# Aggregate: one-hot building eight tiles ahead instead of sixteen, key refills released by half round, owner indices loaded eight at a time

A Trainium2 kernel in raw Bass, reviewed for correctness before it was run.

## The reference

~~~python
import numpy as np
import jax
import jax.numpy as jnp
def _softmax(x, axis=-1):
    return jax.nn.softmax(x, axis=axis)
def _gelu(x):
    return jax.nn.gelu(x, approximate=True)
def _silu(x):
    return jax.nn.silu(x)
def _sigmoid(x):
    return jax.nn.sigmoid(x)
def _layernorm(x, axis=-1, eps=1e-05):
    m = jnp.mean(x, axis=axis, keepdims=True)
    v = jnp.var(x, axis=axis, keepdims=True)
    return (x - m) / jnp.sqrt(v + eps)
def _scatter_add(tgt, idx, src, axis=0):
    return tgt.at[idx].add(src)
def _segment_sum(src, seg, n):
    return jax.ops.segment_sum(src, seg, n)
kernel_name = 'mk_gnn_ffn_d2_gnn_r32_519d69'
def setup_inputs(seed: int=0):
    np.random.seed(seed)
    _w = jnp.asarray
    def _rec_inputs():
        import jax
        import jax.numpy as jnp
        _gk = jax.random.key(seed)
        x = -0.0002117 + 1 * jax.random.normal(jax.random.fold_in(_gk, 1), (3125, 256), jnp.float32)
        src = jax.random.randint(jax.random.fold_in(_gk, 2), (50000,), 0, 3125, jnp.int32)
        dst = jnp.minimum((3125 * jax.random.uniform(jax.random.fold_in(_gk, 3), (50000,)) ** 2.0).astype(jnp.int32), 99999)
        _o = jnp.argsort(dst, stable=True)
        src = src[_o]
        dst = dst[_o]
        edge_weight = jax.random.uniform(jax.random.fold_in(_gk, 13), (50000,), jnp.float32, 0.0, 1)
        return (x, src, dst, edge_weight)
    x, src, dst, edge_weight = _rec_inputs()
    def _L0_gnn_setup():
        import jax, jax.numpy as jnp
        import numpy as np
        N_NODES = 3125
        N_EDGES = 100000
        IN_C = 256
        OUT_C = 256
        key = jax.random.key(seed)
        k1, k2, k3, k4, k5 = jax.random.split(key, 5)
        limit = float(np.sqrt(6.0 / (IN_C + OUT_C)))
        W = jax.random.uniform(k2, (IN_C, OUT_C), jnp.float32, -limit, limit)
        return {'x': jax.random.normal(k1, (N_NODES, IN_C), jnp.float32), 'W': W, 'bias': jnp.zeros((OUT_C,), jnp.float32), 'edge_row': jax.random.randint(k3, (N_EDGES,), 0, N_NODES, jnp.int32), 'edge_col': jax.random.randint(k4, (N_EDGES,), 0, N_NODES, jnp.int32), 'edge_val': jax.random.uniform(k5, (N_EDGES,), jnp.float32)}
    _L0_gnn_all = _L0_gnn_setup()
    _L0_gnn_in = {k: v for k, v in _L0_gnn_all.items() if k in ('W', 'bias')}
    del _L0_gnn_all
    def _L0_ffn_setup():
        import jax, jax.numpy as jnp
        import numpy as np
        NUM_EXPERTS = 8
        TOP_K = 2
        B, S, D = (8, 256, 256)
        def _moe(tokens, router_w, w1, b1, w2, b2):
            N = tokens.shape[0]
            E = router_w.shape[0]
            logits = tokens.astype(jnp.float32) @ router_w.astype(jnp.float32).T
            probs = jax.nn.softmax(logits, axis=-1)
            rw, re = jax.lax.top_k(probs, TOP_K)
            if TOP_K > 1:
                rw = rw / jnp.maximum(rw.sum(-1, keepdims=True), 1e-12)
            rw = rw.astype(tokens.dtype)
            combine = jnp.zeros((N, E), tokens.dtype).at[jnp.arange(N)[:, None], re].set(rw)
            out = tokens
            for e in range(E):
                h = jax.nn.gelu(tokens @ w1[e] + b1[e], approximate=False)
                y = h @ w2[e] + b2[e]
                out = out + combine[:, e:e + 1] * y
            return out
        key = jax.random.key(seed)
        ks = jax.random.split(key, 4)
        scale = 1.0 / np.sqrt(D).astype(np.float32)
        return {'input_embeddings': jax.random.normal(ks[0], (B, S, D), jnp.float32), 'router_w': jax.random.normal(ks[1], (NUM_EXPERTS, D), jnp.float32) * scale, 'w1': jax.random.normal(ks[2], (NUM_EXPERTS, D, D), jnp.float32) * scale, 'b1': jnp.zeros((NUM_EXPERTS, D), jnp.float32), 'w2': jax.random.normal(ks[3], (NUM_EXPERTS, D, D), jnp.float32) * scale, 'b2': jnp.zeros((NUM_EXPERTS, D), jnp.float32)}
    _L0_ffn_all = _L0_ffn_setup()
    _L0_ffn_in = {k: v for k, v in _L0_ffn_all.items() if k in ('router_w', 'w1', 'b1', 'w2', 'b2')}
    del _L0_ffn_all
    def _L1_gnn_setup():
        import jax, jax.numpy as jnp
        import numpy as np
        N_NODES = 3125
        D = 256
        N_LAYERS = 3
        N_EDGES = 100000
        BN_EPS = 1e-05
        def _bn_train(x, gamma, beta):
            m = jnp.mean(x, axis=0)
            v = jnp.var(x, axis=0)
            return gamma * (x - m) * jax.lax.rsqrt(v + BN_EPS) + beta
        key = jax.random.key(seed)
        ks = jax.random.split(key, 16)
        s = 1.0 / np.sqrt(D)
        inp = {'x': jax.random.normal(ks[0], (N_NODES, D), dtype=jnp.float32), 'edge_index': jax.random.randint(ks[1], (2, N_EDGES), 0, N_NODES, dtype=jnp.int64 if jax.config.jax_enable_x64 else jnp.int32), 'edge_weight': jax.random.uniform(ks[2], (N_EDGES,), dtype=jnp.float32), 'W_in': jax.random.uniform(ks[3], (D, D), jnp.float32, -s, s), 'b_in': jax.random.uniform(ks[4], (D,), jnp.float32, -s, s), 'W1': jax.random.uniform(ks[5], (N_LAYERS, D, D), jnp.float32, -s, s), 'b1': jax.random.uniform(ks[6], (N_LAYERS, D), jnp.float32, -s, s), 'g1': jnp.ones((N_LAYERS, D), jnp.float32), 'be1': jnp.zeros((N_LAYERS, D), jnp.float32), 'W2': jax.random.uniform(ks[7], (N_LAYERS, D, D), jnp.float32, -s, s), 'b2': jax.random.uniform(ks[8], (N_LAYERS, D), jnp.float32, -s, s), 'g_out': jnp.ones((N_LAYERS, D), jnp.float32), 'b_out': jnp.zeros((N_LAYERS, D), jnp.float32)}
        return inp
    _L1_gnn_all = _L1_gnn_setup()
    _L1_gnn_in = {k: v for k, v in _L1_gnn_all.items() if k in ('W_in', 'b_in', 'W1', 'b1', 'g1', 'be1', 'W2', 'b2', 'g_out', 'b_out')}
    del _L1_gnn_all
    def _L1_ffn_setup():
        import jax, jax.numpy as jnp
        import numpy as np
        B, S, D, F, E, K = (8, 64, 256, 1024, 8, 2)
        key = jax.random.key(seed)
        ks = jax.random.split(key, 10)
        s = 0.02
        return {'x': jax.random.normal(ks[0], (B, S, D), dtype=jnp.float32), 'Wr': jax.random.normal(ks[1], (D, E), dtype=jnp.float32) * s, 'W1s': jax.random.normal(ks[2], (D, F), dtype=jnp.float32) * s, 'b1s': jnp.zeros((F,), dtype=jnp.float32), 'W2s': jax.random.normal(ks[3], (F, D), dtype=jnp.float32) * s, 'b2s': jnp.zeros((D,), dtype=jnp.float32), 'W1p': jax.random.normal(ks[4], (E, D, F), dtype=jnp.float32) * s, 'b1p': jnp.zeros((E, F), dtype=jnp.float32), 'W2p': jax.random.normal(ks[5], (E, F, D), dtype=jnp.float32) * s, 'b2p': jnp.zeros((E, D), dtype=jnp.float32)}
    _L1_ffn_all = _L1_ffn_setup()
    _L1_ffn_in = {k: v for k, v in _L1_ffn_all.items() if k in ('Wr', 'W1s', 'b1s', 'W2s', 'b2s', 'W1p', 'b1p', 'W2p', 'b2p')}
    del _L1_ffn_all
    return {'x': x, 'src': src, 'dst': dst, 'edge_weight': edge_weight, 'L0_gnn_W': _L0_gnn_in['W'], 'L0_gnn_bias': _L0_gnn_in['bias'], 'L0_ffn_router_w': _L0_ffn_in['router_w'], 'L0_ffn_w1': _L0_ffn_in['w1'], 'L0_ffn_b1': _L0_ffn_in['b1'], 'L0_ffn_w2': _L0_ffn_in['w2'], 'L0_ffn_b2': _L0_ffn_in['b2'], 'L1_gnn_W_in': _L1_gnn_in['W_in'], 'L1_gnn_b_in': _L1_gnn_in['b_in'], 'L1_gnn_W1': _L1_gnn_in['W1'], 'L1_gnn_b1': _L1_gnn_in['b1'], 'L1_gnn_g1': _L1_gnn_in['g1'], 'L1_gnn_be1': _L1_gnn_in['be1'], 'L1_gnn_W2': _L1_gnn_in['W2'], 'L1_gnn_b2': _L1_gnn_in['b2'], 'L1_gnn_g_out': _L1_gnn_in['g_out'], 'L1_gnn_b_out': _L1_gnn_in['b_out'], 'L1_ffn_Wr': _L1_ffn_in['Wr'], 'L1_ffn_W1s': _L1_ffn_in['W1s'], 'L1_ffn_b1s': _L1_ffn_in['b1s'], 'L1_ffn_W2s': _L1_ffn_in['W2s'], 'L1_ffn_b2s': _L1_ffn_in['b2s'], 'L1_ffn_W1p': _L1_ffn_in['W1p'], 'L1_ffn_b1p': _L1_ffn_in['b1p'], 'L1_ffn_W2p': _L1_ffn_in['W2p'], 'L1_ffn_b2p': _L1_ffn_in['b2p']}
def reference(x, src, dst, edge_weight, L0_gnn_W, L0_gnn_bias, L0_ffn_router_w, L0_ffn_w1, L0_ffn_b1, L0_ffn_w2, L0_ffn_b2, L1_gnn_W_in, L1_gnn_b_in, L1_gnn_W1, L1_gnn_b1, L1_gnn_g1, L1_gnn_be1, L1_gnn_W2, L1_gnn_b2, L1_gnn_g_out, L1_gnn_b_out, L1_ffn_Wr, L1_ffn_W1s, L1_ffn_b1s, L1_ffn_W2s, L1_ffn_b2s, L1_ffn_W1p, L1_ffn_b1p, L1_ffn_W2p, L1_ffn_b2p):
    import jax
    import jax.numpy as jnp
    def _L0_gnn_ref(x, W, bias, edge_row, edge_col, edge_val):
        import jax, jax.numpy as jnp
        import numpy as np
        N_NODES = 3125
        N_EDGES = 100000
        IN_C = 256
        OUT_C = 256
        h = x @ W
        msgs = h[edge_col] * edge_val[:, None]
        agg = jax.ops.segment_sum(msgs, edge_row, num_segments=N_NODES)
        return agg + bias
    def _L0_ffn_ref(input_embeddings, router_w, w1, b1, w2, b2):
        import jax, jax.numpy as jnp
        import numpy as np
        NUM_EXPERTS = 8
        TOP_K = 2
        B, S, D = (8, 256, 256)
        def _moe(tokens, router_w, w1, b1, w2, b2):
            N = tokens.shape[0]
            E = router_w.shape[0]
            logits = tokens.astype(jnp.float32) @ router_w.astype(jnp.float32).T
            probs = jax.nn.softmax(logits, axis=-1)
            rw, re = jax.lax.top_k(probs, TOP_K)
            if TOP_K > 1:
                rw = rw / jnp.maximum(rw.sum(-1, keepdims=True), 1e-12)
            rw = rw.astype(tokens.dtype)
            combine = jnp.zeros((N, E), tokens.dtype).at[jnp.arange(N)[:, None], re].set(rw)
            out = tokens
            for e in range(E):
                h = jax.nn.gelu(tokens @ w1[e] + b1[e], approximate=False)
                y = h @ w2[e] + b2[e]
                out = out + combine[:, e:e + 1] * y
            return out
        b, s, d = input_embeddings.shape
        tokens = input_embeddings.reshape(b * s, d)
        return _moe(tokens, router_w, w1, b1, w2, b2).reshape(b, s, d)
    def _L1_gnn_ref(x, edge_index, edge_weight, W_in, b_in, W1, b1, g1, be1, W2, b2, g_out, b_out):
        import jax, jax.numpy as jnp
        import numpy as np
        N_NODES = 3125
        D = 256
        N_LAYERS = 3
        N_EDGES = 100000
        BN_EPS = 1e-05
        def _bn_train(x, gamma, beta):
            m = jnp.mean(x, axis=0)
            v = jnp.var(x, axis=0)
            return gamma * (x - m) * jax.lax.rsqrt(v + BN_EPS) + beta
        row, col = (edge_index[0], edge_index[1])
        h = x @ W_in + b_in
        for l in range(N_LAYERS):
            msgs = edge_weight[:, None] * h[col]
            pooled = jax.ops.segment_sum(msgs, row, num_segments=N_NODES) + h
            hid = jax.nn.relu(_bn_train(pooled @ W1[l] + b1[l], g1[l], be1[l]))
            rep = hid @ W2[l] + b2[l]
            h = jax.nn.relu(_bn_train(rep, g_out[l], b_out[l]))
        return h
    def _L1_ffn_ref(x, Wr, W1s, b1s, W2s, b2s, W1p, b1p, W2p, b2p):
        import jax, jax.numpy as jnp
        import numpy as np
        B, S, D, F, E, K = (8, 64, 256, 1024, 8, 2)
        gelu = lambda t: jax.nn.gelu(t, approximate=False)
        shared = gelu(x @ W1s + b1s) @ W2s + b2s
        rw = jax.nn.softmax(x @ Wr, axis=-1)
        topw, topi = jax.lax.top_k(rw, K)
        topw = topw / jnp.sum(topw, axis=-1, keepdims=True)
        mask = jnp.sum(jax.nn.one_hot(topi, E, dtype=topw.dtype) * topw[..., None], axis=-2)
        h = gelu(jnp.einsum('bsd,edf->bsef', x, W1p) + b1p)
        priv = jnp.einsum('bsef,efd->bsed', h, W2p) + b2p
        routed = jnp.einsum('bsed,bse->bsd', priv, mask)
        return shared + routed
    edge_index = jnp.stack([src, dst])
    x = x + _L0_gnn_ref(_layernorm(x, axis=-1), L0_gnn_W, L0_gnn_bias, src, dst, edge_weight)
    x = x + _L0_ffn_ref(_layernorm(x, axis=-1)[None], L0_ffn_router_w, L0_ffn_w1, L0_ffn_b1, L0_ffn_w2, L0_ffn_b2)[0]
    x = x + _L1_gnn_ref(_layernorm(x, axis=-1), edge_index, edge_weight, L1_gnn_W_in, L1_gnn_b_in, L1_gnn_W1, L1_gnn_b1, L1_gnn_g1, L1_gnn_be1, L1_gnn_W2, L1_gnn_b2, L1_gnn_g_out, L1_gnn_b_out)
    x = x + _L1_ffn_ref(_layernorm(x, axis=-1)[None], L1_ffn_Wr, L1_ffn_W1s, L1_ffn_b1s, L1_ffn_W2s, L1_ffn_b2s, L1_ffn_W1p, L1_ffn_b1p, L1_ffn_W2p, L1_ffn_b2p)[0]
    return x
_drawn_inputs = setup_inputs
def setup_inputs(seed=0):
    import zlib
    import numpy as np
    out = dict(_drawn_inputs(seed))
    spreads = {'L0_gnn_bias': (0.0, 0.1),
     'L0_ffn_b1': (0.0, 0.5),
     'L0_ffn_b2': (0.0, 0.345),
     'L1_gnn_g1': (1.0, 0.2),
     'L1_gnn_be1': (0.0, 0.1),
     'L1_gnn_g_out': (1.0, 0.2),
     'L1_gnn_b_out': (0.0, 0.1),
     'L1_ffn_b1s': (0.0, 0.8),
     'L1_ffn_b2s': (0.0, 0.296),
     'L1_ffn_b1p': (0.0, 0.8),
     'L1_ffn_b2p': (0.0, 0.403)}
    factors = {'L1_gnn_b_in': 2.944, 'L1_gnn_b1': 8.0, 'L1_gnn_b2': 8.0}
    for name, (base, spread) in spreads.items():
        noise = np.random.default_rng([zlib.crc32(name.encode()), seed]).standard_normal(out[name].shape)
        drawn = base * np.exp(spread * noise) if base else spread * noise
        out[name] = jnp.asarray(drawn.astype(out[name].dtype))
    for name, factor in factors.items():
        out[name] = (out[name] * factor).astype(out[name].dtype)
    return out
~~~

## The kernel before

This version passed the check below.

Parts that the change does not touch are left out, as marked.

~~~python
import concourse.bass as bass
from concourse import mybir
from contextlib import ExitStack, contextmanager
fp32 = mybir.dt.float32
int32 = mybir.dt.int32
ALU = mybir.AluOpType
ACT = mybir.ActivationFunctionType
AXIS = mybir.AxisListType
N = 3125
D = 256
P = 125
NT = N // P
KD = D // 128
E = 50000
EJ = E // P
TOP = 2
NX = 8
SLOT = 128
EDGE_TILES = (E + NT * (SLOT - 1)) // SLOT
ROUND = 16
EDGE_PAD = -(-EDGE_TILES // ROUND) * ROUND
BANKS = 8
MOE_TILES = (TOP * N + NX * (SLOT - 1)) // SLOT
SHARED_TILES = -(-N // SLOT)
LN_EPS = 1e-5
BN_EPS = 1e-5
U = 5
CH = 500
CHUNKS = [(s, min(CH, N - s)) for s in range(0, N, CH)]
class Program:
    def __init__(self, nc, ctx):
        self.nc, self.ctx = nc, ctx
        self.own_sems, self.used_sems = [], []
        self.pool_sems = [self.sem(f"arrived{k}") for k in range(ROUND)]
        self.pool_count = [0] * ROUND
    def sb(self, name, shape, dt=fp32, ctx=None):
        return (ctx or self.ctx).enter_context(self.nc.sbuf_tensor(name, shape, dt))
    def arrivals(self, n, total):
        taken = [Arrival(self.pool_sems[k], self.pool_count[k]) for k in range(n)]
        for k in range(n):
            self.pool_count[k] += total[k] if isinstance(total, list) else total
        return taken
    def sem(self, name, ctx=None):
        handle = (ctx or self.ctx).enter_context(self.nc.semaphore(name))
        if ctx is not None:
            self.own_sems.append(handle.num)
        return handle
    @contextmanager
    def block(self):
# ... lines 50 to 96 left out
def slot_buffers(pg, ctx, tag, B):
    sb = lambda n, s, d=fp32: pg.sb(f"{tag}_{n}", s, d, ctx)
    return {"before": sb("before", [P, B]), "total": sb("total", [P, B]),
            "ti": sb("ti", [128, B], int32), "tf": sb("tf", [128, B + 1]), "zero": sb("zero", [128, B]),
            "start": sb("start", [128, B]), "base": sb("base", [P, B]),
# ... lines 102 to 112 left out
class Norm:
    def __init__(self, pg, ctx, tag, use, weight=None, dram=None, features=None, logits=None):
# ... lines 115 to 122 left out
        self.xt = sb("xn_t", [128, U, KD, P])
        self.rows = sb("rows", [P, U, D]) if use == "rows" else None
        self.s_stat, self.s_var, self.s_std = sem("stat"), sem("var"), sem("std")
        self.s_xn, self.s_ring, self.s_tr, self.s_xt = sem("xn"), sem("ring"), sem("tr"), sem("xt")
# ... lines 127 to 129 left out
    def vector(self, dve, x_ready=None):
# ... lines 131 to 137 left out
        with dve.Fori(0, NT) as j:
            nc.vector.bn_stats(self.st[:, bass.ds(j, 1), :], pg.X[:, bass.ds(j, 1), :]).then_inc(self.s_stat, 1)
        dve.wait_ge(self.s_stat, NT)
        st = self.st
# ... lines 142 to 151 left out
        with dve.Fori(0, NT // U) as i:
            for s in range(U):
                j = i * U + s
                nc.vector.tensor_scalar(pg.XN[:, bass.ds(j, 1), :], pg.X[:, bass.ds(j, 1), :],
                                        self.mean[:, bass.ds(j, 1)], self.rstd[:, bass.ds(j, 1)],
                                        ALU.subtract, ALU.mult).then_inc(self.s_xn, 1)
            for s in range(U):
                j = i * U + s
                dve.wait_ge(self.s_tr, U + 1 + j)
                if self.use != "features":
                    dve.wait_ge(self.s_mm, j + 1)
                out = (self.features[:, :, bass.ds(j * P, P)] if self.use == "features"
                       else self.xt[:, s, :, :])
                nc.vector.tensor_copy(out, self.t_psum(s)).then_inc(self.s_xt, 1)
            if self.use == "router":
                for s in range(U):
                    j = i * U + s
                    dve.wait_ge(self.s_mm, U + 1 + j)
                    nc.vector.tensor_copy(self.logits[:, bass.ds(j, 1), :],
                                          pg.ps[0:P, s:s + 1, 256:256 + NX]).then_inc(self.s_out, 1)
    def t_psum(self, s):
        return self.pg.ps[:, s, 0:256].rearrange("p (k q) -> p k q", k=KD)[:, :, 0:P]
    def scalar(self, act):
        nc, pg = self.pg.nc, self.pg
# ... lines 176 to 181 left out
        with act.Fori(0, NT // U) as i:
            for s in range(U):
                j = i * U + s
                act.wait_ge(self.s_xn, j + 1)
                act.wait_ge(self.s_tr, i * U + U)
                nc.scalar.copy(self.ring[:, s:s + 1, :], pg.XN[:, bass.ds(j, 1), :]).then_inc(self.s_ring, 1)
            if self.use == "rows":
                for s in range(U):
# ... lines 190 to 193 left out
                for s in range(U):
                    j = i * U + s
                    act.wait_ge(self.s_out, U + 1 + j)
                    act.dma_start(self.dram[bass.ds(j * P, P), :], self.rows[:, s, :]).then_inc(self.s_st[s], 16)
        if self.use == "rows":
            for s in range(U):
                act.wait_ge(self.s_st[s], 16 * (NT // U) + 16)
    def tensor(self, pe, w_ready=None):
# ... lines 202 to 217 left out
        def product(i, s):
            pe.wait_ge(self.s_xt, U + 1 + i * U + s)
            width = NX if self.use == "router" else D
            for k in range(KD):
                last = nc.tensor.matmul(pg.ps[0:P, s, 256:256 + width], self.xt[:, s, k, :],
# ... lines 223 to 230 left out
def stage_prepare(pg, x, src, dst, edge_weight, w_l0, bias_l0):
    nc = pg.nc
    with ExitStack() as ctx:
# ... lines 234 to 242 left out
        W = sb("w_l0_gnn", [128, KD, D])
# ... lines 244 to 257 left out
        CLEARS = 2
        with pg.block() as block:
            @block.sync
            def _(sp):
                sp.dma_start(src_i[:], src.rearrange("(p j) -> p j", p=P)).then_inc(ld_edge, 16)
                sp.dma_start(dst_i[:], dst.rearrange("(p j) -> p j", p=P)).then_inc(ld_edge, 16)
                sp.dma_start(slot_f[:], edge_weight.rearrange("(p j) -> p j", p=P)).then_inc(ld_edge, 16)
                sp.dma_start(pg.X[:], x.rearrange("(j p) d -> p j d", p=P)).then_inc(ld_x, 16)
                load_weight_chunks(sp, W[:], w_l0, ld_w)
                sp.dma_start(bias[:], bias_l0.partition_broadcast(P)).then_inc(ld_w, 16)
                sp.wait_ge(zeroed, 1)
                for rows, n in ((pg.XS0, MOE_TILES), (pg.XS1, SHARED_TILES + MOE_TILES)):
                    sp.dma_start(rows.rearrange("(t p) d -> p t d", p=128),
                                 zero[:, 0:D].unsqueeze(1).to_broadcast([128, n, D])).then_inc(cleared, 16)
                sp.wait_ge(rows_ok, 1)
                with sp.Fori(0, EJ // 16) as i:
                    for h in range(2):
                        for k in range(8):
                            scat[8 * h + k].wait(sp, 16 * i)
                        cols = bass.ds(i * 16 + 8 * h, 8)
                        sp.dma_start(pay_st[:, h, :, :], pay[:, cols, :]).then_inc(staged[h], 16)
                        sp.dma_start(idx_st[:, h, :], slot_i[:, cols]).then_inc(staged[h], 16)
                for k in range(16):
                    scat[k].wait(sp, 16 * (EJ // 16))
                sp.dma_start(pg.slots[:].rearrange("p c f -> p (c f)"),
                             pg.pay_dram.rearrange("(p c) f -> p (c f)", p=128)).then_inc(s_back, 16)
                sp.wait_ge(s_back, 16)
            @block.gpsimd
            def _(pool):
                pg.clear_used(pool)
                step = Chain(pool, s_pool)
                g = nc.gpsimd
                step(g.memset(zero[:], 0.0))
                pool.sem_inc(zeroed, 1)
                f = {"allow_small_or_imprecise_dtypes": True}
                step(g.iota(pg.col[:], [[1, 128]], base=0, channel_multiplier=0, **f))
                step(g.iota(pg.tiles[:], [[1, EDGE_PAD]], base=0, channel_multiplier=0, **f))
                step(g.iota(pg.part[:], [[1, 1]], base=0, channel_multiplier=1, **f))
                step(g.iota(iota_b[:], [[1, NT]], base=0, channel_multiplier=0, **f))
                step(g.iota(pg.prio[:], [[-1, NX]], base=NX, channel_multiplier=0, **f))
                step(g.memset(pg.ones[:], 1.0))
                pool.sem_inc(s_const, 1)
                piece = 128 // 16
                for k in range(16):
                    rows = slice(k * piece * EDGE_PAD, (k + 1) * piece * EDGE_PAD)
                    pool.dma_start(pg.pay_dram[rows, :].rearrange("(p c) f -> p (c f)", p=piece),
                                   zero[k * piece:(k + 1) * piece, :]).then_inc(wiped[k].sem, 16)
                for k in range(16):
                    wiped[k].wait(pool, 16)
                pool.wait_ge(cleared, 16 * CLEARS)
                with pool.Fori(0, EJ // 16) as i:
                    for h in range(2):
                        pool.wait_ge(staged[h], 32 * i + 32)
                        pool.sem_inc(s_tick, 1)
                        for k in range(8):
                            g.indirect_dma_start(
                                pg.pay_dram, bass.IndirectOffsetOnAxis(ap=idx_st[:, h, k:k + 1], axis=0),
                                pay_st[:, h, k, :], None).then_inc(scat[8 * h + k].sem, 16)
            @block.vector
            def _(dve):
                step = Chain(dve, s_ch)
                v = nc.vector
                dve.wait_ge(s_const, 1)
                step(v.tensor_scalar(pg.ident[:], pg.col[:], pg.part[:, 0:1], None, ALU.is_equal))
                v.tensor_scalar(pg.tri[:], pg.col[:], pg.part[:, 0:1], None, ALU.is_gt).then_inc(tri_ok, 1)
                dve.wait_ge(ld_edge, 48)
                step(v.tensor_copy(src_f[:], src_i[:]))
                step(v.tensor_copy(pay[:, :, 2], dst_i[:]))
                step(v.tensor_copy(pay[:, :, 1], slot_f[:]))
                step(v.memset(pay[:, :, 3], 0.0))
                step(v.tensor_scalar(blk[:], src_f[:], float(P), None, ALU.is_ge))
                for b in range(2, NT):
                    step(v.scalar_tensor_tensor(blk[:], src_f[:], float(P * b), blk[:], ALU.is_ge, ALU.add))
                step(v.scalar_tensor_tensor(pay[:, :, 0], blk[:], -float(P), src_f[:], ALU.mult, ALU.add))
                step(v.tensor_tensor(oh[:], blk[:].unsqueeze(1).to_broadcast([P, NT, EJ]),
                                     iota_b[:].unsqueeze(2).to_broadcast([P, NT, EJ]), ALU.is_equal))
                bucket_slots(nc, step, dve, oh[:], cum[:], EJ, NT, buf, tot_ready, tot_done, slot_f[:])
                step(v.tensor_copy(slot_i[:], slot_f[:]))
                step(v.tensor_scalar(low_i[:], slot_i[:], SLOT - 1, None, ALU.bitwise_and))
                step(v.tensor_scalar(slot_i[:], slot_i[:], 7, None, ALU.arith_shift_right))
                step(v.tensor_copy(slot_f[:], slot_i[:]))
                step(v.tensor_copy(row_f[:], low_i[:]))
                step(v.scalar_tensor_tensor(row_f[:], row_f[:], float(EDGE_PAD), slot_f[:], ALU.mult, ALU.add))
                step(v.tensor_copy(slot_i[:], row_f[:]))
                dve.sem_inc(rows_ok, 1)
                owner_table(nc, step, pg.tiles, buf["start"], NT, EDGE_PAD, owner[:])
                step(v.tensor_scalar(pg.owner_n[:], owner[:], float(P), None, ALU.mult))
                step(v.tensor_copy(pg.owner_t[:], owner[:]))
                norm.vector(dve, (ld_x, 16))
                dve.wait_ge(ld_w, 32)
                step(v.tensor_tensor(pg.X[:], pg.X[:], bias[:].unsqueeze(1).to_broadcast([P, NT, D]), ALU.add))
            @block.tensor
            def _(pe):
                pe.wait_ge(s_const, 1)
                pe.wait_ge(tri_ok, 1)
                bucket_totals(nc, pe, pg, buf, NT, tot_ready, tot_done)
                norm.tensor(pe, (ld_w, 32))
            @block.scalar
            def _(act):
                norm.scalar(act)
class Aggregate:
    def __init__(self, pg, ctx, tag, by, acc):
        self.pg, self.by, self.acc = pg, by, acc
        sb = lambda n, s, d=fp32: pg.sb(f"{tag}_{n}", s, d, ctx)
        sem = lambda n: pg.sem(f"{tag}_{n}", ctx)
        self.G = sb("gathered", [128, ROUND, D])
        self.S = sb("onehot", [128, ROUND, P])
        self.key = sb("key", [128, ROUND, 2])
        self.idx = sb("idx", [128, ROUND], int32)
        self.s_got = pg.arrivals(ROUND, 16 * (EDGE_PAD // ROUND))
        self.s_key, self.s_hot, self.s_mm, self.s_acc, self.s_tick = (
            sem(n) for n in ("key", "hot", "mm", "acc", "tick"))
    def scalar(self, act):
        nc = self.pg.nc
        with act.Fori(0, EDGE_PAD // ROUND) as i:
            for h in range(2):
                for k in range(8 * h, 8 * h + 8):
                    self.s_got[k].wait(act, 16 * i)
                act.wait_ge(self.s_hot, ROUND * i + ROUND)
                cols = bass.ds(i * ROUND + 8 * h, 8)
                half = slice(8 * h, 8 * h + 8)
                nc.scalar.copy(self.idx[:, half], self.pg.slots[:, cols, 2])
                nc.scalar.copy(self.key[:, half, :], self.pg.slots[:, cols, 0:2]).then_inc(self.s_key, 1)
    def gpsimd(self, pool):
        nc = self.pg.nc
        self.pg.clear_used(pool)
        with pool.Fori(0, EDGE_PAD // ROUND) as i:
            for h in range(2):
                pool.wait_ge(self.s_key, 2 * i + h + 1)
                pool.wait_ge(self.s_mm, ROUND * i + 8 * (h + 1))
                pool.sem_inc(self.s_tick, 1)
                for k in range(8 * h, 8 * h + 8):
                    nc.gpsimd.indirect_dma_start(
                        self.G[:, k, :], None, self.pg.H,
                        bass.IndirectOffsetOnAxis(ap=self.idx[:, k:k + 1], axis=0)).then_inc(self.s_got[k].sem, 16)
    def target(self, k):
        b = k % BANKS
        if self.by == "node":
            return self.pg.ps[0:P, b, 0:D]
        return self.pg.ps[:, b, 0:KD * P].rearrange("p (k q) -> p k q", k=KD)
    def tensor(self, pe):
        nc = self.pg.nc
        pe.sem_inc(self.s_mm, ROUND)
        with pe.Fori(0, EDGE_PAD // ROUND) as i:
            for k in range(ROUND):
                self.s_got[k].wait(pe, 16 * i + 16)
                pe.wait_ge(self.s_hot, ROUND * i + ROUND + k + 1)
                pe.wait_ge(self.s_acc, ROUND * i + k + 1)
                out = self.target(k)
                if self.by == "node":
                    last = nc.tensor.matmul(out, self.S[:, k, :], self.G[:, k, :], start=True, stop=True)
                else:
                    for c in range(KD):
                        last = nc.tensor.matmul(out[:, c, :], self.G[:, k, c * 128:(c + 1) * 128],
                                                self.S[:, k, :], start=True, stop=True)
                last.then_inc(self.s_mm, 1)
    def onehot(self, dve, i, k):
        if k % 8 == 0:
            dve.wait_ge(self.s_key, 2 * i + k // 8 + 1)
        dve.wait_ge(self.s_mm, ROUND * i + k + 1)
        self.pg.nc.vector.tensor_scalar(self.S[:, k, :], self.pg.col[:, 0:P], self.key[:, k, 0:1],
                                        self.key[:, k, 1:2], ALU.is_equal, ALU.mult).then_inc(self.s_hot, 1)
    def add(self, dve, i, k):
        nc, t = self.pg.nc, ROUND * i + k
        table = self.pg.owner_t if self.by == "node" else self.pg.owner_n
        own = nc.vector.value_load(table[0:1, bass.ds(t, 1)], min_val=0,
                                   max_val=NT - 1 if self.by == "node" else N - P)
        dve.wait_ge(self.s_mm, ROUND + t + 1)
        dve.wait_ge(self.s_acc, BANKS + t)
        if self.by == "node":
            a, p = self.acc[:, bass.ds(own, 1), :], self.target(k).unsqueeze(1)
        else:
            a, p = self.acc[:, :, bass.ds(own, P)], self.target(k)
        nc.vector.tensor_tensor(a, a, p, ALU.add).then_inc(self.s_acc, 1)
    def vector(self, dve):
        dve.sem_inc(self.s_hot, ROUND)
        dve.sem_inc(self.s_acc, BANKS)
        for k in range(ROUND):
            self.onehot(dve, 0, k)
        last = EDGE_PAD // ROUND - 1
        with dve.Fori(0, last) as i:
            for k in range(ROUND):
                self.add(dve, i, k)
                self.onehot(dve, i + 1, k)
        for k in range(ROUND):
            self.add(dve, last, k)
def stage_aggregate_nodes(pg):
    nc = pg.nc
    with ExitStack() as ctx:
        agg = Aggregate(pg, ctx, "agg0", "node", pg.X)
        with pg.block() as block:
            block.scalar(agg.scalar)
            block.gpsimd(agg.gpsimd)
            block.tensor(agg.tensor)
            block.vector(agg.vector)
def rolled(eng, first, end, unroll, body):
    n = (end - first) // unroll
    if n > 1:
        with eng.Fori(0, n) as i:
            for u in range(unroll):
                body(i * unroll + (first + u), (first + u) % unroll)
    else:
        n = 0
    for t in range(first + n * unroll, end):
        body(t, t % unroll)
class Experts:
    def __init__(self, pg, ctx, tag, F, shared, XS, YS):
        self.pg, self.tag, self.F, self.FK, self.shared, self.XS, self.YS = pg, tag, F, F // 128, shared, XS, YS
        self.T = shared + MOE_TILES
        self.NE = NX + (1 if shared else 0)
        sb = lambda n, s, d=fp32: pg.sb(f"{tag}_{n}", s, d, ctx)
        self.W1 = sb("w1", [128, self.NE, KD, F])
        self.W2 = sb("w2", [128, self.NE, self.FK, D])
        self.b1 = sb("b1", [128, self.NE, self.FK])
        self.b2 = sb("b2", [128, self.NE, D])
        self.wr = sb("wr", [128, KD, NX])
        self.slot_i = sb("slot_i", [P, TOP * NT], int32)
        self.gate = sb("gate", [P, TOP, NT])
        self.owner = sb("owner", [1, self.T], int32)
        self.s_w = pg.sem(f"{tag}_weights")
        self.loads = 16 * (KD + 2 + 2 * NX + (4 if shared else 0))
    def load(self, eng, dst, src):
        with self.pg.nc.allow_non_contiguous_dma(reason="a few vectors, one value a partition"):
            eng.dma_start(dst, src).then_inc(self.s_w, 16)
    def load_weights(self, eng, wr, w1, b1, w2, b2, shared=None):
        for k in range(KD):
            self.load(eng, self.wr[:, k, :], wr(k))
        self.load(eng, self.b1[:, 0:NX, :], b1.rearrange("e (k p) -> p e k", p=128))
        self.load(eng, self.b2[:, 0:NX, :], b2.partition_broadcast(128))
        for e in range(NX):
            self.load(eng, self.W1[:, e, :, :], w1[e].rearrange("(k p) f -> p k f", p=128))
            self.load(eng, self.W2[:, e, :, :], w2[e].rearrange("(k p) f -> p k f", p=128))
        if shared:
            v1, c1, v2, c2 = shared
            self.load(eng, self.W1[:, NX, :, :], v1.rearrange("(k p) f -> p k f", p=128))
            self.load(eng, self.W2[:, NX, :, :], v2.rearrange("(k p) f -> p k f", p=128))
            self.load(eng, self.b1[:, NX, :], c1.rearrange("(k p) -> p k", p=128))
            self.load(eng, self.b2[:, NX, :], c2.partition_broadcast(128))
def stage_route(pg, ex, keep_x=None, load=None):
    nc = pg.nc
    B, J = NX, TOP * NT
    with ExitStack() as ctx:
        sb = lambda n, s, d=fp32: pg.sb(f"{ex.tag}_{n}", s, d, ctx)
        sem = lambda n: pg.sem(f"{ex.tag}_{n}", ctx)
        logit, prob = sb("logit", [P, NT, NX]), sb("prob", [P, NT, NX])
        cand = sb("cand", [P, NT, NX])
        top, best = sb("top", [P, TOP, NT]), sb("best", [P, NT])
        oh, cum = sb("oh", [P, B, J]), sb("cum", [P, B, J])
        slot_f, own = sb("slot_f", [P, J]), sb("own", [1, ex.T])
        buf = slot_buffers(pg, ctx, ex.tag, B)
        s_ch, s_log, s_exp, tot_ready, tot_done, s_kept = (
            sem(n) for n in ("route_chain", "logits", "exp", "tot_ready", "tot_done", "kept"))
        norm = Norm(pg, ctx, ex.tag, "router", weight=ex.wr, logits=logit)
        with pg.block() as block:
            @block.sync
            def _(sp):
                if keep_x is not None:
                    sp.dma_start(keep_x.rearrange("(j p) d -> p j d", p=P), pg.X[:]).then_inc(s_kept, 16)
                if load:
                    load(sp)
                if keep_x is not None:
                    sp.wait_ge(s_kept, 16)
            @block.gpsimd
            def _(pool):
                pg.clear_used(pool)
            @block.tensor
            def _(pe):
                norm.tensor(pe, (ex.s_w, ex.loads))
                bucket_totals(nc, pe, pg, buf, B, tot_ready, tot_done)
            @block.scalar
            def _(act):
                norm.scalar(act)
                act.wait_ge(s_log, 1)
                nc.scalar.activation(prob[:], logit[:], ACT.Exp).then_inc(s_exp, 1)
            @block.vector
            def _(dve):
                v = nc.vector
                step = Chain(dve, s_ch)
                wide = lambda a: a.unsqueeze(2).to_broadcast([P, NT, NX])
                prio = pg.prio[:].unsqueeze(1).to_broadcast([P, NT, NX])
                norm.vector(dve, (s_kept, 16) if keep_x is not None else None)
                dve.wait_ge(norm.s_out, NT + U)
                step(v.tensor_reduce(best[:], logit[:], AXIS.X, ALU.max))
                v.tensor_tensor(logit[:], logit[:], wide(best[:]), ALU.subtract).then_inc(s_log, 1)
                dve.wait_ge(s_exp, 1)
                step(v.tensor_reduce(best[:], prob[:], AXIS.X, ALU.add))
                step(v.reciprocal(best[:], best[:]))
                step(v.tensor_tensor(prob[:], prob[:], wide(best[:]), ALU.mult))
                for c in range(TOP):
                    picked = oh[:, :, c * NT:(c + 1) * NT].rearrange("p e j -> p j e")
                    step(v.tensor_reduce(top[:, c, :], prob[:], AXIS.X, ALU.max))
                    step(v.tensor_tensor(cand[:], prob[:], wide(top[:, c, :]), ALU.is_equal))
                    step(v.tensor_tensor(cand[:], cand[:], prio, ALU.mult))
                    step(v.tensor_reduce(best[:], cand[:], AXIS.X, ALU.max))
                    step(v.tensor_tensor(picked, cand[:], wide(best[:]), ALU.is_equal))
                    if c + 1 < TOP:
                        step(v.scalar_tensor_tensor(prob[:], picked, -2.0, prob[:], ALU.mult, ALU.add))
                step(v.tensor_tensor(best[:], top[:, 0, :], top[:, 1, :], ALU.add))
                step(v.tensor_scalar(best[:], best[:], 1e-12, None, ALU.max))
                step(v.reciprocal(best[:], best[:]))
                for c in range(TOP):
                    step(v.tensor_tensor(ex.gate[:, c, :], top[:, c, :], best[:], ALU.mult))
                bucket_slots(nc, step, dve, oh[:], cum[:], J, B, buf, tot_ready, tot_done, slot_f[:])
                if ex.shared:
                    step(v.tensor_scalar(slot_f[:], slot_f[:], float(ex.shared * SLOT), None, ALU.add))
                    step(v.memset(own[:, 0:ex.shared], float(NX)))
                step(v.tensor_copy(ex.slot_i[:], slot_f[:]))
                owner_table(nc, step, pg.tiles, buf["start"], B, MOE_TILES, own[:, ex.shared:])
                step(v.tensor_copy(ex.owner[:], own[:]))
def stage_experts(pg, ex, residual=None):
    nc = pg.nc
    F, FK, T = ex.F, ex.FK, ex.T
    R = 2
    NB = -(-F // 512)
    with ExitStack() as ctx:
# ... lines 573 to 583 left out
        ps_t, ps_y = pg.ps[:, 3:3 + NB, :], pg.ps[:, 5, 0:D]
        tile_rows = lambda ap, t: ap[bass.ds(t * SLOT, SLOT), :]
        def times16(t, r):
            return (t - r) * (16 // R) + 16
        def stored16(t, r):
            return (t - r) * (16 // R)
        with pg.block() as block:
            @block.gpsimd
            def _(pool):
                pg.clear_used(pool)
                for c in range(TOP):
                    for j in range(NT):
                        nc.gpsimd.indirect_dma_start(
                            ex.XS, bass.IndirectOffsetOnAxis(ap=ex.slot_i[:, c * NT + j:c * NT + j + 1], axis=0),
                            pg.XN[:, j, :], None).then_inc(s_sc.sem, 16)
                def store(t, r):
# ... lines 600 to 617 left out
            def _(pe):
                pe.sem_inc(s_a, R)
                pe.wait_ge(ex.s_w, ex.loads)
                def expert(t):
                    return nc.tensor.value_load(ex.owner[0:1, bass.ds(t, 1)], min_val=0, max_val=ex.NE - 1)
                def x_transpose(t, r):
                    pe.wait_ge(s_ld[r], times16(t, r))
# ... lines 625 to 629 left out
                def fc1(t, r):
# ... lines 631 to 633 left out
                    for n in range(NB):
                        w = min(512, F)
                        for k in range(KD):
                            last = nc.tensor.matmul(ps_h[:, n, 0:w], xt[:, r, k, :],
                                                    ex.W1[:, bass.ds(e, 1), k, n * 512:n * 512 + w]
                                                    .rearrange("p o w -> p (o w)"),
                                                    start=(k == 0), stop=(k == KD - 1))
# ... lines 641 to 648 left out
                def fc2(t, r):
# ... lines 650 to 652 left out
                    for k in range(FK):
                        last = nc.tensor.matmul(ps_y, ht[:, r, k, :], ex.W2[:, bass.ds(e, 1), k, :]
                                                .rearrange("p o w -> p (o w)"),
                                                start=(k == 0), stop=(k == FK - 1))
# ... lines 657 to 677 left out
            def _(act):
                act.sem_inc(s_g, 1)
                def gelu(t, r):
                    e = nc.scalar.value_load(ex.owner[0:1, bass.ds(t, 1)], min_val=0, max_val=ex.NE - 1)
                    act.wait_ge(s_c, t + 1)
                    act.wait_ge(s_d, t + 1)
                    for k in range(FK):
                        last = nc.scalar.activation(
                            ht[:, r, k, :], ps_t[:, k // 4, (k % 4) * 128:(k % 4) * 128 + 128], ACT.Gelu,
                            bias=ex.b1[:, bass.ds(e, 1), k])
                    last.then_inc(s_g, 1)
                rolled(act, 0, T, R, gelu)
            @block.vector
            def _(dve):
# ... lines 692 to 710 left out
                def y_copy(t, r):
                    e = v.value_load(ex.owner[0:1, bass.ds(t, 1)], min_val=0, max_val=ex.NE - 1)
                    dve.wait_ge(s_d, t + R + 1)
                    s_st[r].wait(dve, stored16(t, r))
                    v.tensor_tensor(y[:, r, :], ps_y, ex.b2[:, bass.ds(e, 1), :].rearrange("p o d -> p (o d)"),
                                    ALU.add).then_inc(s_y, 1)
                def body(t, r):
# ... lines 718 to 732 left out
def stage_combine(pg, ex, out=None, x_kept=None):
    nc = pg.nc
    RG = 4
    with ExitStack() as ctx:
        sb = lambda n, s, d=fp32: pg.sb(f"{ex.tag}_{n}", s, d, ctx)
        sem = lambda n: pg.sem(f"{ex.tag}_{n}", ctx)
        g = sb("g", [P, RG, TOP, D])
        xk = sb("xk", [P, RG, TOP, D]) if out is not None else None
        s_g = pg.arrivals(RG, [32 * ((NT - r + RG - 1) // RG) for r in range(RG)])
        s_k = [sem(f"k{r}") for r in range(RG)]
        s_o = [sem(f"o{r}") for r in range(RG)]
        s_sum, s_tick, s_ch = sem("sum"), sem("ctick"), sem("cchain")
        with pg.block() as block:
            @block.gpsimd
            def _(pool):
                pg.clear_used(pool)
                for j in range(NT):
# ... lines 750 to 752 left out
                    for c in range(TOP):
                        nc.gpsimd.indirect_dma_start(
                            g[:, r, c, :], None, ex.YS, bass.IndirectOffsetOnAxis(
                                ap=ex.slot_i[:, c * NT + j:c * NT + j + 1], axis=0)).then_inc(s_g[r].sem, 16)
            @block.sync
            def _(sp):
                if out is None:
                    return
                def store(j):
                    sp.wait_ge(s_sum, j + 1)
# ... lines 763 to 776 left out
            def _(dve):
                v = nc.vector
                step = Chain(dve, s_ch)
                for j in range(NT):
                    r = j % RG
                    a = pg.X[:, j, :] if out is None else xk[:, r, 0, :]
                    if out is not None:
                        dve.wait_ge(s_k[r], 32 * (j // RG + 1))
# ... lines 785 to 789 left out
class Dense:
# ... lines 791 to 853 left out
    def ring_fill(self, act, src, which):
# ... lines 855 to 857 left out
        with act.Fori(0, NT // U) as i:
            for s in range(U):
# ... lines 860 to 862 left out
                for k in range(KD):
                    a = src[:, k, bass.ds(j * P, P)]
                    if which is None:
                        last = nc.scalar.copy(self.ring[:, s, k, :], a)
                    else:
                        last = nc.scalar.activation(self.ring[:, s, k, :], a, ACT.Relu,
                                                    bias=self.shift[:, which, k:k + 1],
                                                    scale=self.scale[:, which, k:k + 1])
                last.then_inc(self.s_ring, 1)
    def ring_keep(self, pool, dst):
        pool.sem_inc(self.s_kept, U)
        with pool.Fori(0, NT // U) as i:
            for s in range(U):
                j = i * U + s
                pool.wait_ge(self.s_ring, j + 1)
                self.pg.nc.gpsimd.tensor_copy(dst[:, :, bass.ds(j * P, P)], self.ring[:, s, :, :]).then_inc(self.s_kept, 1)
    def ring_transpose(self, pe):
        nc, ps = self.pg.nc, self.pg.ps
# ... lines 881 to 899 left out
    def rows_store(self, sp):
        for s in range(U):
            sp.sem_inc(self.s_st[s], 16)
        with sp.Fori(0, NT // U) as i:
            for s in range(U):
                j = i * U + s
                sp.wait_ge(self.s_row, U + 1 + j)
                sp.dma_start(self.pg.H[bass.ds(j * P, P), :], self.rows[:, s, :]).then_inc(self.s_st[s], 16)
        for s in range(U):
            sp.wait_ge(self.s_st[s], 16 * (NT // U) + 16)
    def rows_add(self, dve, X):
        v, ps = self.pg.nc.vector, self.pg.ps
        dve.sem_inc(self.s_row, U)
        with dve.Fori(0, NT // U) as i:
            for s in range(U):
                j = i * U + s
                dve.wait_ge(self.s_tr, U + 1 + j)
                x = X[:, bass.ds(j, 1), :]
                v.tensor_tensor(x, x, ps[0:P, s:s + 1, 0:D], ALU.add).then_inc(self.s_row, 1)
def stage_network(pg, w_in, b_in, w1, b1, g1, be1, w2, b2, g_out, b_out):
    nc = pg.nc
    L = w1.shape[0]
    with ExitStack() as ctx:
        hf, z1, z2 = (pg.sb(n, [128, KD, N], ctx=ctx) for n in ("h_features", "z1", "z2"))
        W = pg.sb("gnn_w", [128, 1 + 2 * L, KD, D], ctx=ctx)
# ... lines 925 to 967 left out
        for layer in range(L):
# ... lines 969 to 975 left out
            with ExitStack() as c:
# ... lines 977 to 979 left out
                with pg.block() as block:
# ... lines 981 to 994 left out
                    def _(dve):
# ... lines 996 to 998 left out
                        if final:
                            d.rows_add(dve, pg.X)
                        else:
                            d.rows_out(dve)
                    @block.gpsimd
                    def _(pool):
                        pg.clear_used(pool)
                        if final:
                            pool.sem_inc(d.s_kept, NT + U)
                        else:
                            d.ring_keep(pool, h)
                    @block.sync
# ... lines 1011 to 1017 left out
def build(nc, x, src, dst, edge_weight, L0_gnn_W, L0_gnn_bias, L0_ffn_router_w, L0_ffn_w1, L0_ffn_b1,
# ... lines 1019 to 1021 left out
    with ExitStack() as ctx:
        pg = Program(nc, ctx)
        pg.ps = ctx.enter_context(nc.psum_tensor("ps", [128, 8, 512], fp32))
# ... lines 1025 to 1032 left out
        pg.H = nc.dram_tensor("h_rows", [N, D], fp32).ap()
        pg.pay_dram = nc.dram_tensor("payloads", [128 * EDGE_PAD, 4], fp32).ap()
        pg.XS0 = nc.dram_tensor("expert_rows0", [MOE_TILES * SLOT, D], fp32).ap()
        pg.YS0 = nc.dram_tensor("expert_out0", [MOE_TILES * SLOT, D], fp32).ap()
        pg.x_kept = nc.dram_tensor("x_kept", [N, D], fp32).ap()
        ST = SHARED_TILES + MOE_TILES
        pg.XS1 = nc.dram_tensor("expert_rows1", [ST * SLOT, D], fp32).ap()
        pg.YS1 = nc.dram_tensor("expert_out1", [ST * SLOT, D], fp32).ap()
        edges = ctx.enter_context(ExitStack())
        pg.slots = pg.sb("slots", [128, EDGE_PAD, 4], ctx=edges)
        pg.owner_t = pg.sb("owner_t", [1, EDGE_PAD], int32, ctx=edges)
        pg.owner_n = pg.sb("owner_n", [1, EDGE_PAD], int32, ctx=edges)
        with ExitStack() as c1:
            pg.XN = pg.sb("XN0", [P, NT, D], ctx=c1)
# ... lines 1047 to 1070 left out
_INS = ['x', 'src', 'dst', 'edge_weight', 'L0_gnn_W', 'L0_gnn_bias', 'L0_ffn_router_w', 'L0_ffn_w1',
# ... lines 1072 to 1075 left out
_OUTS = [((N, D), 'float32')]
def kernel(**inputs):
    import numpy as _np
    import concourse.bacc as _bacc
    from concourse import mybir as _mybir
    from concourse.bass_utils import run_bass_kernel_spmd as _run
    nc = _bacc.Bacc("TRN2", target_bir_lowering=False, num_devices=1)
    arrays, args = {}, []
    for name in _INS:
        a = _np.ascontiguousarray(inputs[name])
        arrays[f"in_{name}_dram"] = a
        args.append(nc.dram_tensor(f"in_{name}_dram", a.shape, _mybir.dt.from_np(a.dtype), kind="ExternalInput").ap())
    for i, (shape, dtype) in enumerate(_OUTS):
        dt = _mybir.dt.from_np(_np.dtype(dtype))
        args.append(nc.dram_tensor(f"out_{i}_dram", shape, dt, kind="ExternalOutput").ap())
    build(nc, *args)
    r = _run(nc, [arrays], core_ids=[0])
    got = tuple(r.results[0][f"out_{i}_dram"] for i in range(len(_OUTS)))
    return got[0]
~~~

## The change

The edge aggregation runs in rounds of sixteen tiles, and the Vector engine loaded one owner index from memory for every tile it added. The new version loads eight owner indices with one call per half round and hands them to `add`. One-hot matrices are now built eight tiles ahead of the add instead of sixteen. The Scalar engine may refill each half of `key` and `idx` as soon as that half has been consumed, so the gathers for the next round can start earlier.

~~~diff
--- before.py
+++ after.py
@@ -372,9 +372,9 @@
         with act.Fori(0, EDGE_PAD // ROUND) as i:
             for h in range(2):
                 for k in range(8 * h, 8 * h + 8):
                     self.s_got[k].wait(act, 16 * i)
-                act.wait_ge(self.s_hot, ROUND * i + ROUND)
+                act.wait_ge(self.s_hot, ROUND * i + 8 * (h + 1))
                 cols = bass.ds(i * ROUND + 8 * h, 8)
                 half = slice(8 * h, 8 * h + 8)
                 nc.scalar.copy(self.idx[:, half], self.pg.slots[:, cols, 2])
                 nc.scalar.copy(self.key[:, half, :], self.pg.slots[:, cols, 0:2]).then_inc(self.s_key, 1)
@@ -416,13 +416,16 @@
             dve.wait_ge(self.s_key, 2 * i + k // 8 + 1)
         dve.wait_ge(self.s_mm, ROUND * i + k + 1)
         self.pg.nc.vector.tensor_scalar(self.S[:, k, :], self.pg.col[:, 0:P], self.key[:, k, 0:1],
                                         self.key[:, k, 1:2], ALU.is_equal, ALU.mult).then_inc(self.s_hot, 1)
-    def add(self, dve, i, k):
+    def owners(self, i, h):
+        table = self.pg.owner_t if self.by == "node" else self.pg.owner_n
+        _, own = self.pg.nc.values_load_multi_w_load_instructions(
+            table[0:1, bass.ds(ROUND * i + 8 * h, 8)], engines=(mybir.EngineType.DVE,),
+            min_val=0, max_val=NT - 1 if self.by == "node" else N - P)
+        return own
+    def add(self, dve, i, k, own):
         nc, t = self.pg.nc, ROUND * i + k
-        table = self.pg.owner_t if self.by == "node" else self.pg.owner_n
-        own = nc.vector.value_load(table[0:1, bass.ds(t, 1)], min_val=0,
-                                   max_val=NT - 1 if self.by == "node" else N - P)
         dve.wait_ge(self.s_mm, ROUND + t + 1)
         dve.wait_ge(self.s_acc, BANKS + t)
         if self.by == "node":
             a, p = self.acc[:, bass.ds(own, 1), :], self.target(k).unsqueeze(1)
@@ -431,17 +434,27 @@
         nc.vector.tensor_tensor(a, a, p, ALU.add).then_inc(self.s_acc, 1)
     def vector(self, dve):
         dve.sem_inc(self.s_hot, ROUND)
         dve.sem_inc(self.s_acc, BANKS)
-        for k in range(ROUND):
+        for k in range(8):
             self.onehot(dve, 0, k)
         last = EDGE_PAD // ROUND - 1
         with dve.Fori(0, last) as i:
-            for k in range(ROUND):
-                self.add(dve, i, k)
+            own = self.owners(i, 0)
+            for k in range(8):
+                self.add(dve, i, k, own[k])
+                self.onehot(dve, i, k + 8)
+            own = self.owners(i, 1)
+            for k in range(8):
+                self.add(dve, i, k + 8, own[k])
                 self.onehot(dve, i + 1, k)
-        for k in range(ROUND):
-            self.add(dve, last, k)
+        own = self.owners(last, 0)
+        for k in range(8):
+            self.add(dve, last, k, own[k])
+            self.onehot(dve, last, k + 8)
+        own = self.owners(last, 1)
+        for k in range(8):
+            self.add(dve, last, k + 8, own[k])
 def stage_aggregate_nodes(pg):
     nc = pg.nc
     with ExitStack() as ctx:
         agg = Aggregate(pg, ctx, "agg0", "node", pg.X)
~~~

## The check

The check is the build for the chip, then a run in the instruction-level simulator with its race detector on. The run must end, and the outputs must be finite and agree with the reference within bounds. The ways it can end:

A. it passes
B. a data race: two accesses to the same memory (SBUF, PSUM or DRAM) that nothing orders, a PSUM bank conflict among them
C. a semaphore race: a wait that different increments can meet, or an increment or clear that is not ordered with a wait and can change what the wait sees
D. deadlock or hang: instructions wait on each other for ever, whether the build finds the cycle, the simulator stops, or the run times out
E. NaN or inf turns up in an output or on the way
F. wrong values: finite, but they differ from the reference by more than the check allows
G. a read of memory that was never written or still holds another tile's data, or an access out of bounds
H. the build refuses the kernel: no space, an operand or instruction that the hardware rules do not allow, or a check of the builder such as low-precision accumulation
I. the chip stops the program with an error

## The review, before the run

**`key` refill (ACT writes, DVE reads).** This is the only ordering that was loosened. `s_hot` starts at 16, from `dve.sem_inc(self.s_hot, ROUND)`. The wait `ROUND * i + 8 * (h + 1)` therefore means that 16i + 8h − 8 one-hots are finished.
- For h=0 that is 16(i−1)+8, so one-hots 0..7 of the previous round have read `key[:, 0:8]`.
- For h=1 it is 16i, so the whole previous round has been read.
- Trip 0 needs 8 and 16, and the initial 16 meets both.

One-hots are still issued in tile order: 8 in the prologue, 16 in each of 25 trips and 8 at the end. That is 416 = `EDGE_PAD`, so the count maps to the tiles exactly. While ACT writes half 0, DVE may read half 1, but those bytes are disjoint.

**`idx` (ACT writes, gather reads).** `self.s_got[k].wait(act, 16 * i)` still requires the previous gather of each slot in the half to be complete. Gather i cannot be issued before `s_key`, which follows that wait, so no second DMA can satisfy it.

**`key` read side.** `onehot` waits on `s_key` only when `k % 8 == 0`. The new calls pass k = 8 first in the first half, which waits for 2i+2. They pass k = 0 of round i+1 first in the second half, which waits for 2(i+1)+1. Both precede the first read of their half, and the epilogue also starts at k = 8.

**`S` reuse.** `onehot(i, k)` waits for `s_mm` ≥ 16i+k+1. With the initial 16, that means matmul (i−1, k) is done. PE waits for `s_hot` ≥ 16i+16+k+1, which is one-hot (i, k) itself.

**PSUM banks.** Matmul t waits for `s_acc` ≥ t+1 with 8 preloaded, so add t−8 on the same bank is done. Add t waits for matmul t. Neither line changed.

**Deadlock.** Add t needs matmul t, which needs one-hot t and add t−8. DVE now issues one-hot t right after add t−8, so both come earlier in its stream.
- One-hot (i+1, 0) needs key (i+1, 0), which needs one-hots (i, 0..7) and gathers (i, 0..7). Adds (i, 0..7) have already passed matmuls that consumed those gathers.
- One-hot (i, 8) needs key (i, 1), which needs 16i one-hots, and 16i+8 exist by then. Its gathers (i−1, 8..15) were consumed by adds already passed.
- Pool needs the key and the previous round's matmuls of that half. No cycle closes.

**`G`.** The gather for (i, h) still waits for `s_mm` ≥ 16i+8(h+1), so the previous round's matmuls of that half have read the buffer.

**Owner values.** `owners(i, 0)` covers tiles 16i..16i+7 and `owners(i, 1)` the next eight. `own[k]` is paired with `add(..., k)` and `add(..., k + 8)` accordingly. The last slice ends at 25·16+8+8 = 416, inside the table. The tables were written in an earlier stage and are constant here. The bounds `NT - 1` and `N - P` are the same as before.

**Accumulation.** Adds keep tile order and each waits for its predecessor through `s_acc` ≥ 8+t. The read-modify-write of `acc` is ordered, and the sums come out in the same order as before.

**Least trusted place.** This is `values_load_multi_w_load_instructions`: its return order, its acceptance of a tuple for `engines`, and eight registers live at once on DVE beside address and wait expressions. The name fits `_, own`. The earlier body already loaded sixteen values per trip, though each was short-lived, so eight live registers look affordable. If the call is wrong, the failure would appear at build time.

A 0.83, B 0.03, C 0.02, D 0.03, E 0.005, F 0.02, G 0.01, H 0.05, I 0.005

Forecast: A.

## The result

The version passed the check.

## Which parts matter

Each of these was run through the same check:

- the change without its part at lines 376 to 376 (from `act.wait_ge(self.s_hot, ROUND * i + ROUND)`) of the kernel before: passed the check
- the change without its part at lines 435 to 435 (from `for k in range(ROUND):`) of the kernel before: failed with a data race ("RaceCondition: Single-core race (core 0) / WRITE(agg0_onehot) without proper synchronization with prior op WRITE(agg0_onehot) which is DVE instruction #175, but this WRITE is only synchronized with DVE instructions through #167. / Prior Instruction I-1120 : DVE TensorScalarPtr wait:S[agg0_mm]>=9 out=[dt.float32@agg0_onehot_set+1000:[[2000, 128], [1, 125]]] in=[dt.float32@col_set:[[128, 128], [1, 125]], dt.float32@agg0_key_set+16:[[32, 128], [1, 1]], dt.float32@agg0_key_set+17:[[32, 128], [1, 1]]] op0=AluOpType.is_equal reverse0=False op1=AluOpType.mult r")

## Why

The change keeps one property everywhere: one-hots are issued in tile order, each exactly once. That lets a value of `s_hot` stand for a definite tile.

**The prologue must match the loop.** `EDGE_PAD` is 416, so `last` is 25. One-hots number 8 before the loop, 16 in each of 25 trips and 8 at the end, which makes 416.

The run that kept `for k in range(ROUND):` in the prologue shows what a mismatch does. Tiles 8..15 are then built before the loop and again in trip 0.
- The tool names a prior write at `agg0_onehot_set+1000`. That is slot 8, since 8 × 125 = 1000.
- Its wait is `S[agg0_mm]>=9`, the value for i = 0, k = 8. The preload of 16 meets it at once, so the wait orders nothing for a second build of that slot.
- Before that second build, DVE has passed only `add` of tile 0. That waits for matmul 0, which waits for one-hot 0. If each one-hot takes one number, #167 is one-hot 0 and #175 is one-hot 8, eight later. This fits "only synchronized with DVE instructions through #167".

In the version that passed, `onehot(dve, i, k + 8)` for i ≥ 1 rewrites a slot last written one round earlier. The line `dve.wait_ge(self.s_mm, ROUND * i + k + 1)`, called with k + 8, requires the previous round's matmul on that slot. That matmul itself waited for the earlier one-hot through `s_hot`.

**The loosened `key` refill.** With 16 preloaded, `ROUND * i + 8 * (h + 1)` requires 16(i−1)+8 one-hots for h = 0 and 16i for h = 1. For i ≥ 1 the last eight of each count are the readers of the half to be overwritten. Writing `8 * h` instead would drop the half's own readers. `s_got` would not replace them, because it orders gathers and not one-hots (not run).

**The old wait also works.** The run without the part at line 376 passed. Under `ROUND * i + ROUND`, both halves of `key` for round i+1 need every one-hot of round i. DVE issues the last of these in the first half of trip i, before one-hot (i+1, 0). The looser wait is therefore not needed for correctness. A stricter one could close a cycle: requiring eight more than `ROUND * i + ROUND` for h = 0 would make `key` (i, 0) wait for one-hots (i, 0..7), which need that very key (not run).

**No cycle from the shorter lookahead.** In DVE's order, one-hot t comes directly after add t−8. Matmul t needs both, and add t comes later. The gathers that one-hot (i+1, 0) depends on are those of (i, 0..7). Matmuls (i, 0..7) waited for them, and adds (i, 0..7) have already waited for those matmuls.

**Owner indices.** `owners(i, 0)` starts at 16i and `owners(i, 1)` at 16i+8. They are paired with `add(dve, i, k, own[k])` and `add(dve, i, k + 8, own[k])`. Swapping the halves would add sums to other nodes, wherever the swapped owners differ, without upsetting any semaphore (not run).

**Not settled.** No run isolates the owner loading, or the loosened wait with the old sixteen-ahead stream. Nothing shows that either part saves time.

## On a chip

A simulator pass does not show that the looser `key` wait or the grouped owner loads make the kernel faster on a chip; no run shown measures that. The unchanged line `nc.scalar.copy(self.idx[:, half], self.pg.slots[:, cols, 2])` carries no increment of its own, so the gather's read of `idx` rests on the `key` copy behind it finishing later; that is read from the code and was not tried on a chip.

## The review in hindsight

The forecast was right. The deciding step was the count "8 in the prologue, 16 in each of 25 trips and 8 at the end. That is 416 = `EDGE_PAD`, so the count maps to the tiles exactly." The run with the old prologue breaks precisely that count, and it fails as a write against a write on a slot of `S`.

The reading of the loosened wait was also sound. It turned 16i + 8h − 8 into the one-hots that had read each half of `key`.

The review named the grouped load call as the place deserving the least trust, as a matter for the build. The build accepted it, and the outputs agreed. A wrong order among the eight owner values would have shown as wrong values and not at build time. The run with a part left out shows that the prologue length is a place where a small slip is fatal. The review checked that number but did not say what a wrong value would do. That is no error in its argument.

## What to carry to other kernels

When the lookahead of a software pipeline is shortened, count prologue, trips and epilogue against the number of tiles, because a prologue of the old length builds some tiles twice. A wait that a preloaded semaphore already meets orders nothing that comes after the preload, so a repeated write that no other wait orders can be reported as a race even on one engine. When a wait is loosened by half a round, subtract the preload and check that the remaining count names every reader of the bytes to be overwritten.
